# A change to a kernel

A Trainium2 kernel in raw Bass. Each change is traced through the code before it is run; then its result is given, and at the end why.

## The inputs

From the reference program:

~~~python
kernel_name = 'mk_gnn_preln_d4_gnn_r16_4f8170'
~~~

The reference program's inputs, by name, type and shape:

~~~text
x: float32 [625, 512]
src: int32 [20000]
dst: int32 [20000]
edge_attr_4: float32 [20000, 4]
edge_attr_64: float32 [20000, 64]
edge_attr_8: float32 [20000, 8]
edge_type_8: int32 [20000]
edge_weight: float32 [20000]
L0_gnn_W: float32 [512, 1024]
L0_gnn_b: float32 [512]
L1_gnn_basis0: float32 [4, 512, 512]
L1_gnn_comp0: float32 [8, 4]
L1_gnn_bias0: float32 [512]
L1_gnn_loop0: float32 [512, 512]
L1_gnn_basis1: float32 [4, 512, 512]
L1_gnn_comp1: float32 [8, 4]
L1_gnn_bias1: float32 [512]
L1_gnn_loop1: float32 [512, 512]
L2_gnn_W_up0: float32 [128, 128]
L2_gnn_W_up1: float32 [128, 128]
L2_gnn_W_mlp1: float32 [8, 64]
L2_gnn_W_mlp2: float32 [64, 64]
L2_gnn_W_mlp3: float32 [64, 64]
L2_gnn_W_mlp4: float32 [64, 512]
L2_gnn_W_out0: float32 [256, 128]
L2_gnn_W_out1: float32 [256, 128]
L3_gnn_W1: float32 [1088, 512]
L3_gnn_b1: float32 [512]
L3_gnn_W2: float32 [512, 512]
L3_gnn_b2: float32 [512]
L3_gnn_W3: float32 [1024, 512]
L3_gnn_b3: float32 [512]
L3_gnn_W4: float32 [512, 512]
L3_gnn_b4: float32 [512]
L3_gnn_gamma: float32 [512]
L3_gnn_beta: float32 [512]
~~~

## The kernel

This version passes the check below. Parts that the changes do not touch are left out, as marked.

~~~python
import numpy as np
import concourse.bass as bass
from concourse import mybir
from contextlib import ExitStack
FP32 = mybir.dt.float32
BF16 = mybir.dt.bfloat16
FP16 = mybir.dt.float16
I32 = mybir.dt.int32
U32 = mybir.dt.uint32
ALU = mybir.AluOpType
ACT = mybir.ActivationFunctionType
AX = mybir.AxisListType
P = 128
NODES, D, EDGES = 625, 512, 20000
NB, BN = 5, 125
EP = 125
EC = EDGES // EP
TG = 4
SG = TG * P
RING = 4
NG = (EDGES + NB * (SG - 1)) // SG
# ... lines 22 to 24 left out
A64, A8, SMALL, SRC, DST = 0, 64, 72, 77, 78
Y, WEIGHT = 0, 4
RELS, BASES = 8, 4
MUL, HID = 128, 64
CELL = 16
# ... lines 30 to 33 left out
PT = 2 * NI
# ... lines 35 to 37 left out
COEFS = 2 * BASES
# ... lines 39 to 43 left out
    def __init__(self, nc, args, out):
        self.nc, self.inp, self.out = nc, args, out
        self.keep = ExitStack()
    def sb(self, name, shape, dt=FP32, ctx=None):
        return (ctx or self.keep).enter_context(self.nc.sbuf_tensor(name, shape, dt))
def constants(pg):
    nc = pg.nc
    pg.iota_free = pg.sb("iota_free", [P, P])
    pg.iota_src = pg.sb("iota_src", [P, PW], FP16)
    pg.iota_lane = pg.sb("iota_lane", [P, PT], BF16)
    pg.iota16 = pg.sb("iota16", [P, P], BF16)
    pg.lane_no = pg.sb("lane_no", [P, 1])
    pg.ident = pg.sb("ident", [P, P])
    pg.ones = pg.sb("ones", [P, P])
    pg.ident16 = pg.sb("ident16", [P, P], BF16)
    pg.before = pg.sb("before", [P, P])
    pg.ln2 = pg.sb("ln2", [P, 1])
    pg.record = pg.sb("slot_record", [P, NT, 4])
    pg.src_row = pg.sb("src_row", [P, NT], U32)
    pg.dst_in_block = pg.sb("dst_in_block", [P, NT])
    pg.block_of_tile = pg.sb("block_of_tile", [P, NT])
    pg.block_of_group = pg.sb("block_of_group", [1, NG], I32)
    pg.slot_row = pg.sb("slot_row", [EP, EC], U32)
    pg.x = pg.sb("x", [BN, NB, D])
    pg.h_room = pg.sb("h", [P, NB, D])
    pg.h = pg.h_room[0:BN, :, :]
    pg.hT = pg.sb("hT", [P, D // P, NODES])
    pg.sorted = nc.dram_tensor("sorted_records", [NT * P, RECORD], FP32).ap()
    pg.pair_keep, pg.pair_once = ExitStack(), ExitStack()
    pg.pairs = pg.sb("pairs", [P, NB, COEFS + 1, PW], ctx=pg.pair_keep)
    pg.edge_record = pg.sb("edge_record", [P, LANDED, RECORD], ctx=pg.pair_keep)
    pg.pair_src = pg.sb("pair_src", [P, PT], ctx=pg.pair_once)
    pg.pair_cell = pg.sb("pair_cell", [P, PT, CELL], BF16, pg.pair_once)
    pg.pair_high = pg.sb("pair_high", [P, PT, COEFS + 1], BF16, pg.pair_once)
    pg.pair_rest = pg.sb("pair_rest", [P, PT, COEFS], FP16, pg.pair_once)
    pg.pair_lane = pg.sb("pair_lane", [EP, EC], ctx=pg.pair_once)
    pg.pair_tile = pg.sb("pair_tile", [EP, EC], ctx=pg.pair_once)
    pg.key_part = pg.sb("key_part", [EP, 2, EC], ctx=pg.pair_once)
    pg.weight_part = pg.sb("weight_part", [EP, 3, EC], ctx=pg.pair_once)
    pg.late_ends = pg.sb("late_ends", [EP, EC - EARLY, 2], ctx=pg.pair_once)
    pg.column_of_item = pg.sb("column_of_item", [1, NI], I32, pg.pair_once)
    room = pg.pairs[:, :, :, :].rearrange("p s n d -> p (s n d)")
    late, rank, empty = (EC - EARLY) * RECORD, EC * BUCKETS, NT * RECORD // 5
    pg.late_record = room[0:EP, 0:late].rearrange("p (j r) -> p j r", r=RECORD)
    pg.bucket_rank = room[0:EP, late:late + rank].rearrange("p (b j) -> p b j", j=EC)
    pg.blank = room[:, late + rank:late + rank + empty]
    halves = room[0:EP, late + rank + empty:late + rank + empty + rank].bitcast(BF16)
    pg.first_in_row = halves[:, 0:rank].rearrange("p (b j) -> p b j", j=EC)
    pg.bucket_mine = halves[:, rank:2 * rank].rearrange("p (b j) -> p b j", j=EC)
    used = late + rank + empty + rank
    pg.bucket_slot = room[0:EP, used:used + rank].rearrange("p (j b) -> p j b", b=BUCKETS)
    pg.emptied = pg.keep.enter_context(nc.semaphore("emptied"))
    pg.x_in = pg.keep.enter_context(nc.semaphore("x_in"))
    pg.record_in = pg.keep.enter_context(nc.semaphore("late_record_in"))
    pg.scattered = pg.keep.enter_context(nc.semaphore("record_scattered"))
    pg.arrived = [pg.keep.enter_context(nc.semaphore(f"arrived{b}")) for b in range(RING * TG)]
    pg.landed = [0] * (RING * TG)
    with nc.semaphore("filled") as filled, nc.Block() as block:
# ... lines 102 to 123 left out
def place_edges(pg):
    nc = pg.nc
    with ExitStack() as ctx:
        edge_values = pg.h_room[0:EP, :, :].rearrange("p b d -> p (b d)")[:, 0:14 * EC].rearrange("p (n j) -> p n j", j=EC)
        src, rel, dst, block_of, in_block, sub, low, weight, key1, slot, unit = (edge_values[:, n, :] for n in range(11))
# ... lines 129 to 194 left out
        def _(act):
            def fill(to, value):
                parts, size = to.shape
# ... lines 198 to 234 left out
            def link(ins):
                done[0] += 1
                ins.then_inc(sem["chain"], 1)
                dve.wait_ge(sem["chain"], done[0])
# ... lines 239 to 338 left out
def order_pairs(pg):
    nc = pg.nc
    with ExitStack() as ctx:
# ... lines 342 to 346 left out
        room = pg.h_room[:, :, :].rearrange("p b d -> p (b d)")
        masks = room[:, 0:RELS * PT].rearrange("p (r t) -> p r t", t=PT)
        rel, weight = (room[:, (RELS + n) * PT:(RELS + n + 1) * PT] for n in range(2))
        low = room[:, (RELS + 2) * PT:(RELS + 2) * PT + PT // 2].bitcast(BF16)
# ... lines 351 to 354 left out
        pg.minus_src = room_T[:, PT * COEFS:PT * (COEFS + 1)]
        coef = room_T[:, 0:PT * COEFS].rearrange("p (t n) -> p t n", n=COEFS)
        slots_ps = ctx.enter_context(nc.psum_tensor("pair_slots_ps", [P, 3, 512], FP32))
        lanes_hot, keys_hot, weights_hot, free, zeroed, placed, comp_in, chain = (
            ctx.enter_context(nc.semaphore(n)) for n in (
# ... lines 360 to 375 left out
        def _(pe):
            pe.sem_inc(free, 4)
# ... lines 378 to 396 left out
        def _(act):
# ... lines 398 to 407 left out
            pairs = pg.pairs[:, :, :, :].rearrange("p s n d -> p (s n d)")
            size = pairs.shape[1] // 4
# ... lines 410 to 413 left out
        def _(dve):
            done = [0]
            def link(ins):
                done[0] += 1
                ins.then_inc(chain, 1)
                dve.wait_ge(chain, done[0])
# ... lines 420 to 475 left out
def build_pairs(pg):
    nc = pg.nc
    ROUND = 4
    with ExitStack() as ctx:
        src_hot = pg.sb("src_hot", [P, 2, 2, PW], BF16, ctx)
        src_off = pg.sb("src_off", [P, PW], FP16, ctx)
        high = pg.sb("cell_high", [P, 2, 2, COEFS + 1, CELL], BF16, ctx)
        rest = pg.sb("cell_rest", [P, 2, 2, COEFS, CELL], FP16, ctx)
        ps = [ctx.enter_context(nc.psum_tensor(f"pairs_ps{h}", [P, 6, 256], FP32)) for h in range(2)]
        first_hot, off_made, second_hot, cells_made, used, added = (
            ctx.enter_context(nc.semaphore(f"pairs_{n}"))
# ... lines 487 to 495 left out
        def _(pe):
            pe.sem_inc(used, 2)
            with pe.Fori(0, NI // 2) as i:
                for h in range(2):
# ... lines 500 to 502 left out
                    for k in range(2):
# ... lines 504 to 507 left out
                        for sb in range(NB):
# ... lines 509 to 512 left out
                            last = nc.tensor.matmul(ps[h][:, sb, 0:COEFS * CELL], hot,
# ... lines 514 to 517 left out
        def _(pool):
            with pool.Fori(0, NI // 2) as i:
                for h in range(2):
# ... lines 521 to 524 left out
                    for to, of in ((high, pg.pair_high), (rest, pg.pair_rest)):
# ... lines 526 to 531 left out
        def _(act):
            act.sem_inc(second_hot, 1)
            with act.Fori(0, NI // 2) as i:
                for h in range(2):
                    g = 2 * i + h
                    act.wait_ge(second_hot, g + 1)
                    nc.scalar.activation(src_off[:, :], pg.iota_src[:, :], ACT.Abs,
                                         bias=pg.minus_src[:, bass.ds(2 * g + 1, 1)]).then_inc(off_made, 1)
                    act.wait_ge(off_made, g + 1)
                    act.wait_ge(used, g + 1)
                    nc.scalar.activation(src_hot[:, h, 1, :], src_off[:, :], ACT.Relu, bias=pg.ones[:, 0:1],
                                         scale=-1.0).then_inc(second_hot, 1)
            act.wait_ge(pg.record_in, 16)
            for n, column in enumerate((SRC, DST)):
                nc.scalar.copy(pg.edge_record[0:EP, 0:EC - EARLY, column], pg.late_ends[:, :, n])
        @block.vector
        def _(dve):
# ... lines 549 to 552 left out
            def add(g, h):
# ... lines 554 to 557 left out
                into = pg.pairs[:, :, :, bass.ds(at, CELL)]
                nc.vector.tensor_tensor(into, into, ps[h][:, 0:NB, 0:(COEFS + 1) * CELL]
                                        .rearrange("p s (n d) -> p s n d", d=CELL), ALU.add).then_inc(added, 1)
            dve.sem_inc(added, 2)
# ... lines 562 to 565 left out
                    add(ROUND * i + h, h % 2)
            operand(NI - 1, 1)
            add(NI - 2, 0)
            add(NI - 1, 1)
    pg.pair_once.close()
def gather_sems(pg, ctx, tag, ring=2):
    nc = pg.nc
    sems = {n: ctx.enter_context(nc.semaphore(f"{tag}_{n}")) for n in ("idx_copied", "gather_free", "passed")}
    sems["arrived"] = pg.arrived
    sems["before"] = list(pg.landed)
# ... lines 576 to 582 stand in the diff
        mv = pg.sb(f"{tag}_mv", [BN, NB, 2], ctx=ctx)
        sd = pg.sb(f"{tag}_sd", [BN, NB], ctx=ctx)
# ... lines 585 to 593 stand in the diff
            for b in range(NB):
                last = nc.vector.bn_stats(out=stats[:, b, :], in_=pg.x[:, b, :])
            last.then_inc(chain, 1)
            dve.wait_ge(chain, 1)
            for b in range(NB):
                last = nc.vector.bn_aggr(out=mv[:, b, :], in_=stats[:, b, :])
            last.then_inc(chain, 1)
            dve.wait_ge(chain, 2)
            nc.vector.tensor_scalar(sd[:, :], mv[:, :, 1], EPS, None, ALU.add).then_inc(var, 1)
            dve.wait_ge(root, 1)
            nc.vector.reciprocal(rs[:, :], sd[:, :]).then_inc(chain, 1)
# ... lines 605 to 613 stand in the diff
            nc.scalar.sqrt(sd[:, :], sd[:, :]).then_inc(root, 1)
            act.wait_ge(scaled, 1)
# ... lines 616 to 627 stand in the diff
                pe.wait_ge(normed, b + 1)
                if b >= 2:
                    pe.wait_ge(taken, b - 1)
                for f in range(D // P):
                    last = nc.tensor.transpose(ps[b % 2][:, f, 0:BN], pg.h[:, b, f * P:(f + 1) * P],
                                               pg.ident[0:BN, 0:BN])
                last.then_inc(turned, 1)
def transpose_nodes(pg, tag, src, dst, blocks_of_columns):
    nc = pg.nc
    with ExitStack() as ctx:
        ps = [ctx.enter_context(nc.psum_tensor(f"{tag}_ps{i}", [P, 4, P], FP32)) for i in range(2)]
        turned, taken = (ctx.enter_context(nc.semaphore(f"{tag}_{n}")) for n in ("turned", "taken"))
        block = ctx.enter_context(nc.Block())
        steps = [(b, f0) for b in range(NB) for f0 in range(0, blocks_of_columns, 4)]
        @block.tensor
        def _(pe):
            for n, (b, f0) in enumerate(steps):
                if n >= 2:
                    pe.wait_ge(taken, n - 1)
                for f in range(4):
                    last = nc.tensor.transpose(ps[n % 2][:, f, 0:BN], src[:, b, (f0 + f) * P:(f0 + f + 1) * P],
                                               pg.ident[0:BN, 0:BN])
                last.then_inc(turned, 1)
        @block.vector
        def _(dve):
            for n, (b, f0) in enumerate(steps):
                dve.wait_ge(turned, n + 1)
                nc.vector.tensor_copy(dst[:, f0:f0 + 4, b * BN:(b + 1) * BN], ps[n % 2][:, :, 0:BN]).then_inc(taken, 1)
def row_on_all(row, partitions):
    return row.rearrange("(a n) -> a n", a=1).broadcast_to([partitions, row.shape[0]])
def weight_rows(w):
    return w.rearrange("(f p) n -> p f n", p=P)
def node_stage(pg, tag, loads, products, finish, scalar_finish=None):
    nc = pg.nc
    with ExitStack() as ctx:
        ps = [ctx.enter_context(nc.psum_tensor(f"{tag}_ps{i}", [P, D], FP32)) for i in range(2)]
        loaded, made, taken, chain, half, given = (ctx.enter_context(nc.semaphore(f"{tag}_{n}"))
                                                   for n in ("loaded", "made", "taken", "chain", "half", "given"))
        block = ctx.enter_context(nc.Block())
        @block.sync
        def _(sp):
            for to, src in loads:
                sp.dma_start(to, src).then_inc(loaded, 16)
            sp.wait_ge(loaded, 16 * len(loads))
        @block.tensor
        def _(pe):
            pe.wait_ge(loaded, 16 * len(loads))
            for b in range(NB):
                if b >= 2:
                    pe.wait_ge(taken, b - 1)
                products(b, ps[b % 2]).then_inc(made, 1)
        @block.vector
        def _(dve):
            done = [0]
            def link(ins):
                done[0] += 1
                ins.then_inc(chain, 1)
                dve.wait_ge(chain, done[0])
            dve.wait_ge(loaded, 16 * len(loads))
            for b in range(NB):
                dve.wait_ge(made, b + 1)
                finish(b, ps[b % 2][0:BN, :], link).then_inc(taken, 1)
def accumulate(nc, out, pairs):
    for n, (lhsT, rhs) in enumerate(pairs):
        last = nc.tensor.matmul(out, lhsT, rhs, start=(n == 0), stop=(n == len(pairs) - 1))
    return last
def nodes_of(b):
    return slice(b * BN, (b + 1) * BN)
def pair_columns(pg, sb, n, b):
    return pg.pairs[0:BN, sb, n, b * P:(b + 1) * P]
def neighbor_mean(pg, total):
    nc = pg.nc
    with ExitStack() as ctx:
        count = pg.sb("count0", [BN, NB], ctx=ctx)
        share = pg.sb("share0", [BN, NB], ctx=ctx)
        ps = [ctx.enter_context(nc.psum_tensor(f"mean_ps{n}", [P, D], FP32)) for n in range(2)]
        count_ps = ctx.enter_context(nc.psum_tensor("count_ps", [P, D], FP32))
        made, taken, chain = (ctx.enter_context(nc.semaphore(f"mean_{n}")) for n in ("made", "taken", "chain"))
        block = ctx.enter_context(nc.Block())
        @block.tensor
        def _(pe):
            for b in range(NB):
                accumulate(nc, count_ps[:, b:b + 1],
                           [(pair_columns(pg, sb, COEFS, b), pg.ones[0:BN, 0:1]) for sb in range(NB)])\
                    .then_inc(made, 1)
            for b in range(NB):
                if b >= 2:
                    pe.wait_ge(taken, b - 1)
                accumulate(nc, ps[b % 2][:, :], [(pair_columns(pg, sb, COEFS, b), pg.h[:, sb, :])
# ... lines 717 to 722 stand in the diff
            nc.vector.reciprocal(share[:, :], count[:, :]).then_inc(chain, 1)
            dve.wait_ge(chain, 2)
            for b in range(NB):
                dve.wait_ge(made, NB + b + 1)
                nc.vector.tensor_scalar(total[:, b, :], ps[b % 2][0:BN, :], share[:, b:b + 1], None,
                                        ALU.mult).then_inc(taken, 1)
def normalize0(pg):
    normalize(pg, "n0")
def layer0(pg):
    nc = pg.nc
    with ExitStack() as ctx:
        totalT = pg.sb("total0T", [P, 4, NODES], ctx=ctx)
        with ExitStack() as early:
            total = pg.sb("total0", [BN, NB, D], ctx=early)
            neighbor_mean(pg, total)
            transpose_nodes(pg, "t0", total, totalT, 4)
        w = pg.sb("w0", [P, 8, D], ctx=ctx)
        bias = pg.sb("bias0", [BN, D], ctx=ctx)
        def products(b, ps):
            return accumulate(nc, ps[0:BN, :], [(pg.hT[:, f, nodes_of(b)], w[:, f, :]) for f in range(4)]
                              + [(totalT[:, f, nodes_of(b)], w[:, 4 + f, :]) for f in range(4)])
        def finish(b, ps, link):
            link(nc.vector.tensor_tensor(pg.x[:, b, :], pg.x[:, b, :], ps, ALU.add))
# ... lines 746 to 784 stand in the diff
                ctx.enter_context(nc.semaphore(f"attr_{n}")) for n in (
                    "high_made", "low_made", "turned_made", "turned_taken", "stored", "chunk_read", "small_made", "small_taken",
                    "small_stored"))
            landed = [ctx.enter_context(nc.semaphore(f"attr_landed{n}")) for n in range(2)]
        block = ctx.enter_context(nc.Block())
        def chunk(n):
# ... lines 791 to 803 stand in the diff
                    sp.wait_ge(chunk_read, n - 1)
# ... lines 805 to 839 stand in the diff
                pool.wait_ge(pg.record_in, 16)
# ... lines 841 to 858 stand in the diff
                    pe.wait_ge(turned_taken, u)
                for t in range(UT):
# ... lines 861 to 893 stand in the diff
                    if n >= 1:
                        pe.wait_ge(small_taken, n)
                    for s in range(sets.start, sets.stop):
                        last = nc.tensor.transpose(attr_ps[:, s % 4, :], small[:, s, :, :].rearrange("p t a -> p (t a)"),
                                                   pg.ident[:, :])
                    last.then_inc(small_made, 1)
        @block.scalar
        def _(act):
            def take(u):
                act.wait_ge(turned_made, u + 1)
# ... lines 904 to 923 stand in the diff
            done = [0]
            def link(ins):
# ... lines 926 to 945 stand in the diff
                    link(nc.vector.tensor_copy(small[:, :, :, :].rearrange("p s t a -> p (s t) a")[:, at, :],
# ... lines 947 to 972 stand in the diff
        body(g, g, g)
    with eng.Fori(1, NG // RING - 1) as i:
        for r in range(RING):
            body(RING * i + r, r, RING)
    for r in range(RING):
        body(NG - RING + r, r, NG - RING + r)
def message_pass(pg, tag, tableU, total):
    nc = pg.nc
    M = 8 * MUL
    LAST = NG - 1
    HALF = SG // 2
    with ExitStack() as ctx:
# ... lines 985 to 1003 left out
        (zeroed, loaded, parts_made, cleared, hot_ready, scattered, layer_made, layer_done, low_made,
         tp_ready, t2_ready, q_chain, msg_dve, msg_act, added) = (
            ctx.enter_context(nc.semaphore(f"u_{n}")) for n in (
                "zeroed", "loaded", "parts_made", "cleared", "hot_ready", "scattered", "layer_made",
                "layer_done", "low_made", "tp_ready", "t2_ready", "q_chain", "msg_dve", "msg_act", "added"))
        attr_in = [ctx.enter_context(nc.semaphore(f"u_attr_in{h}")) for h in range(2)]
# ... lines 1010 to 1013 left out
        def _(sp):
            sp.sem_inc(layer_made, 6)
            sp.wait_ge(zeroed, 4)
            for to, src in ((w1, "W_mlp1"), (w2, "W_mlp2"), (w3, "W_mlp3")):
                rows = pg.inp[f"L2_gnn_{src}"].shape[0]
                for n in range(2):
                    sp.dma_start(to[n * rows:(n + 1) * rows, n * HID:(n + 1) * HID],
                                 pg.inp[f"L2_gnn_{src}"]).then_inc(loaded, 16)
            for n in range(2):
                sp.dma_start(w4[n * HID:(n + 1) * HID, n, :], pg.inp["L2_gnn_W_mlp4"]).then_inc(loaded, 16)
# ... lines 1024 to 1031 left out
        def _(pool):
            free, arrived, earlier = sems["gather_free"], sems["arrived"], sems["before"]
            idx_copied, passed = sems["idx_copied"], sems["passed"]
            def gather_rows(g, r):
                pool.wait_ge(free, (g + 1) * TG)
                pool.sem_inc(passed, 1)
                nc.gpsimd.tensor_copy(idx[:, r, :], pg.src_row[:, bass.ds(g * TG, TG)]).then_inc(idx_copied, 1)
                pool.wait_ge(idx_copied, g + 1)
                pool.sem_inc(passed, 1)
# ... lines 1041 to 1059 left out
        def _(pe):
# ... lines 1061 to 1067 left out
            def path_weights(g, h, k):
                cols = slice((k % 2) * P, (k % 2 + 1) * P)
                if k == 0:
                    pe.wait_ge(low_made, g + 1)
                high, low = upper(hid3[:, h, cols]), hid3_low[:, h, cols]
# ... lines 1073 to 1126 left out
        def _(dve):
            def hid3_low_part(g, h):
                dve.wait_ge(layer_done, 3 * g + 3)
                nc.vector.tensor_tensor(hid3_low[:, h, :], hid3[:, h, :], upper(hid3[:, h, :]),
                                        ALU.subtract).then_inc(low_made, 1)
# ... lines 1132 to 1137 left out
            def paths(g, r, k, more):
# ... lines 1139 to 1167 left out
                if k == TG - 1:
                    dve.wait_ge(msg_dve, t + 1 + TG)
                    dve.sem_inc(sems["gather_free"], TG)
# ... lines 1171 to 1183 left out
            dve.sem_inc(sems["gather_free"], RING * TG)
            dve.sem_inc(msg_dve, TG)
            dve.sem_inc(scattered, 2 * TG)
# ... lines 1187 to 1200 left out
def layer2(pg):
# ... lines 1202 to 1204 left out
    with ExitStack() as ctx:
        total = pg.sb("total2", [BN, NB, 8 * MUL], ctx=ctx)
        with ExitStack() as up:
# ... lines 1208 to 1226 left out
            with nc.semaphore("up_out") as stored, nc.Block() as block:
# ... lines 1228 to 1246 left out
        def finish(b, ps, link):
            link(nc.vector.scalar_tensor_tensor(out=pg.x[:, b, 0:MUL], in0=ps[:, 0:MUL], scalar=float(scale),
                                                in1=pg.x[:, b, 0:MUL], op0=ALU.mult, op1=ALU.add))
            link(nc.vector.scalar_tensor_tensor(out=pg.x[:, b, 0:MUL], in0=p4_ps[b % 2][0:BN, 0:MUL],
                                                scalar=float(scale / np.sqrt(3.0)), in1=pg.x[:, b, 0:MUL],
                                                op0=ALU.mult, op1=ALU.add))
            xv = pg.x[:, b, MUL:D].rearrange("p (u m) -> p m u", m=3)
            return nc.vector.scalar_tensor_tensor(out=xv, in0=ps[:, MUL:D].rearrange("p (m u) -> p m u", m=3),
                                                  scalar=float(scale), in1=xv, op0=ALU.mult, op1=ALU.add)
# ... lines 1256 to 1259 left out
def dst_rows(pg):
    nc = pg.nc
    pg.dst_row = nc.dram_tensor("dst_row", [NG, SG], BF16).ap()
    with ExitStack() as ctx:
        turned = pg.sb("dst_turned", [P, 2, P], BF16, ctx)
        ps = ctx.enter_context(nc.psum_tensor("dst_ps", [P, 2, P], FP32))
        made, taken, stored = (ctx.enter_context(nc.semaphore(f"dst_{n}")) for n in ("made", "taken", "stored"))
# ... lines 1267 to 1286 left out
def edge_mlp_pass(pg, table_src, by_dst, w_attr, w_attr_rest, w2, bias2, total):
    nc = pg.nc
    UNITS = 2 * NG
    AHEAD = 4
    with ExitStack() as ctx:
# ... lines 1292 to 1298 left out
        first = pg.sb("e_first", [P, 2, 4, SG], ctx=ctx)
# ... lines 1300 to 1308 left out
        (cleared, hot_ready, scattered, hotT_ready, dst_ready, pre_ready, grown1, clamped1, act1_chain, den1_ready,
         mish1_ready, low1, two_ready, two_biased, grown2, clamped2, act2_chain, den2_ready, mish2_ready,
         low2, added) = (
            ctx.enter_context(nc.semaphore(f"e_{n}")) for n in (
# ... lines 1313 to 1337 left out
        def _(pool):
# ... lines 1339 to 1350 left out
            def low_of_first(n, r, u):
                pool.wait_ge(mish1_ready, n + 1 + 2)
                full = first[:, r % 2, 2 * u:2 * u + 2, :]
# ... lines 1354 to 1377 left out
        def _(pe):
            def first_layer(n, g, r, u):
# ... lines 1380 to 1388 left out
                for i in range(2):
                    f = 2 * u + i
                    cols = slice(f * P, (f + 1) * P)
# ... lines 1392 to 1402 left out
            def second_layer(n, g, r, u, i):
# ... lines 1404 to 1407 left out
                pairs = []
                for f in range(4):
                    high, low = upper(first[:, r % 2, f, tile]), first_low[:, r % 2, f, tile]
# ... lines 1411 to 1437 left out
        def _(act):
# ... lines 1439 to 1446 left out
            def square1(n, u):
                act.wait_ge(clamped1, n + 1)
                nc.scalar.activation(act1[:, u, :, :], act1[:, u, :, :], ACT.Square,
                                     bias=pg.ones[:, 0:1]).then_inc(act1_chain, 1)
            def square2(n, u):
                act.wait_ge(clamped2, n + 1)
                nc.scalar.activation(act2[:, u, :, :], act2[:, u, :, :], ACT.Square,
                                     bias=pg.ones[:, 0:1]).then_inc(act2_chain, 1)
            def log1(n, u):
                act.wait_ge(act1_chain, 2 * n + 1)
                nc.scalar.activation(act1[:, u, :, :], act1[:, u, :, :], ACT.Ln,
                                     bias=pg.ones[:, 0:1]).then_inc(act1_chain, 1)
            def log2(n, u):
                act.wait_ge(act2_chain, 2 * n + 1)
                nc.scalar.activation(act2[:, u, :, :], act2[:, u, :, :], ACT.Ln,
                                     bias=pg.ones[:, 0:1]).then_inc(act2_chain, 1)
            def share1(n, u):
                act.wait_ge(act1_chain, 2 * n + 2)
                nc.scalar.activation(act1[:, u, :, :], act1[:, u, :, :], ACT.Exp, scale=-1.0,
                                     bias=pg.ln2[:, 0:1]).then_inc(den1_ready, 1)
            def share2(n, u):
                act.wait_ge(act2_chain, 2 * n + 2)
                nc.scalar.activation(act2[:, u, :, :], act2[:, u, :, :], ACT.Exp, scale=-1.0,
                                     bias=pg.ln2[:, 0:1]).then_inc(den2_ready, 1)
# ... lines 1471 to 1679 left out
        def finish(b, ps, link):
            link(nc.vector.tensor_tensor(e[:, b, :], pg.h[:, b, :], ps, ALU.add))
            return nc.vector.tensor_tensor(e[:, b, :], e[:, b, :], rows["b4"][:, :], ALU.add)
# ... lines 1683 to 1701 left out
                def link(ins):
                    done[0] += 1
                    ins.then_inc(chain, 1)
                    dve.wait_ge(chain, done[0])
# ... lines 1706 to 1729 left out
    pg = Program(nc, args, out)
# ... lines 1731 to 1752 left out
~~~

## The check

Each version is built for the chip and then run in the instruction-level simulator with its race detector on. The run must end, and the outputs must be finite and agree with the reference within bounds. A version can fail by a data race, a semaphore race, a deadlock, NaN or inf, wrong values, a read of memory that it has not written, or a refusal by the build. The simulator fills memory that was never written with NaN and refuses most reads of bytes that still belong to an earlier tile. The race detector takes semaphore waits and drains, with what follows from them, as order. Queue order serves between TensorE's matmuls and transposes, except in the row-tile case below; on another engine it does not order a compute instruction's write after an earlier compute instruction's read, whatever the distance. It also counts as data races, when nothing orders them, two engines on one PSUM bank and 32-partition quadrant, reads included; two matmuls from different row tiles of one tiling mode into one bank and quadrant; and two Pool instructions in which different Q7 cores both read or both write the same 16 partitions, the cores being counted from each operand's start partition. A wait on an engine's compute instruction covers its earlier compute instructions. Most reads of SBUF or PSUM bytes last written under another tensor's name are refused, padding included.

## Change 1, to the kernel above

~~~diff
--- before.py
+++ after.py
@@ -576,7 +576,7 @@
     for b in range(ring * TG):
         pg.landed[b] += 16 * (NG // ring)
     return sems
-def normalize(pg, tag, h_table=None):
+def normalize(pg, tag, h_table=None, room=None):
     nc = pg.nc
     with ExitStack() as ctx:
         stats = pg.sb(f"{tag}_stats", [BN, NB, 6], ctx=ctx)
@@ -585,9 +585,9 @@
         rs = pg.sb(f"{tag}_rs", [BN, NB], ctx=ctx)
         nmr = pg.sb(f"{tag}_nmr", [BN, NB], ctx=ctx)
         ps = [ctx.enter_context(nc.psum_tensor(f"{tag}_ps{i}", [P, D // P, P], FP32)) for i in range(2)]
-        chain, var, root, scaled, normed, turned, taken, stored = (
+        chain, var, root, scaled, normed, turned, high_made, taken, stored = (
             ctx.enter_context(nc.semaphore(f"{tag}_{n}"))
-            for n in ("chain", "var", "root", "scaled", "normed", "turned", "taken", "stored"))
+            for n in ("chain", "var", "root", "scaled", "normed", "turned", "high_made", "taken", "stored"))
         block = ctx.enter_context(nc.Block())
         @block.vector
         def _(dve):
@@ -605,9 +605,16 @@
             dve.wait_ge(chain, 3)
             nc.vector.scalar_tensor_tensor(out=nmr[:, :], in0=mv[:, :, 0], scalar=-1.0, in1=rs[:, :],
                                            op0=ALU.mult, op1=ALU.mult).then_inc(scaled, 1)
-            for b in range(NB):
-                dve.wait_ge(turned, b + 1)
-                nc.vector.tensor_copy(pg.hT[:, :, b * BN:(b + 1) * BN], ps[b % 2][:, :, 0:BN]).then_inc(taken, 1)
+            if room is None:
+                for b in range(NB):
+                    dve.wait_ge(turned, b + 1)
+                    nc.vector.tensor_copy(pg.hT[:, :, nodes_of(b)], ps[b % 2][:, :, 0:BN]).then_inc(taken, 1)
+            else:
+                conv_weight_low(pg, room, dve, 0)
+                for b in range(NB):
+                    dve.wait_ge(high_made, b + 1)
+                    nc.vector.tensor_tensor(hT_parts(pg)[:, 1, :, nodes_of(b)], ps[b % 2][:, :, 0:BN],
+                                            hT_parts(pg)[:, 0, :, nodes_of(b)], ALU.subtract).then_inc(taken, 1)
         @block.scalar
         def _(act):
             act.wait_ge(var, 1)
@@ -616,12 +623,21 @@
             for b in range(NB):
                 nc.scalar.activation(pg.h[:, b, :], pg.x[:, b, :], ACT.Relu, bias=nmr[:, b:b + 1],
                                      scale=rs[:, b:b + 1]).then_inc(normed, 1)
+            if room is not None:
+                conv_weight_high(pg, room, act, 0)
+                for b in range(NB):
+                    act.wait_ge(turned, b + 1)
+                    nc.scalar.copy(hT_parts(pg)[:, 0, :, nodes_of(b)], ps[b % 2][:, :, 0:BN]).then_inc(high_made, 1)
         @block.sync
         def _(sp):
             if h_table is not None:
                 sp.wait_ge(normed, NB)
                 sp.dma_start(h_table.rearrange("(b p) d -> p b d", p=BN), pg.h[:, :, :]).then_inc(stored, 16)
                 sp.wait_ge(stored, 16)
+            if room is not None:
+                load_conv_weight(pg, room, sp, 0)
+                for c in range(CONVS):
+                    sp.dma_start(room.bias[:, c, :], row_on_all(pg.inp[f"L1_gnn_bias{c}"], BN)).then_inc(room.bias_in, 16)
         @block.tensor
         def _(pe):
             for b in range(NB):
@@ -717,6 +733,8 @@
                                                  for sb in range(NB)]).then_inc(made, 1)
         @block.vector
         def _(dve):
+            for n in range(BASES):
+                split_pairs(pg, n)
             dve.wait_ge(made, NB)
             nc.vector.tensor_scalar(count[:, :], count_ps[0:BN, 0:NB], 1.0, None, ALU.max).then_inc(chain, 1)
             dve.wait_ge(chain, 1)
@@ -746,39 +764,72 @@
             return nc.vector.tensor_tensor(pg.x[:, b, :], pg.x[:, b, :], bias[:, :], ALU.add)
         node_stage(pg, "w0s", [(w[:, :, :], weight_rows(pg.inp["L0_gnn_W"])),
                                (bias[:, :], row_on_all(pg.inp["L0_gnn_b"], BN))], products, finish)
-def relation_conv(pg, c):
+CONVS = 2
+UT = 2 * TG
+class ConvRoom:
+    def __init__(self, pg, ctx):
+        nc = pg.nc
+        self.full = pg.sb("conv_w", [P, 4, D], ctx=ctx)
+        self.parts = pg.sb("conv_w_parts", [P, 2, 2, 4, D], BF16, ctx)
+        self.spare = pg.pairs[:, :, COEFS, :]
+        self.mixed = self.spare[:, :, 0:D].bitcast(BF16).rearrange("p n (a d) -> p n a d", a=2)
+        self.bias = pg.sb("conv_bias", [BN, CONVS, D], ctx=ctx)
+        self.w_in, self.w_high, self.w_split, self.w_read, self.bias_in = (
+            ctx.enter_context(nc.semaphore(f"conv_{n}")) for n in ("w_in", "w_high", "w_split", "w_read", "bias_in"))
+def load_conv_weight(pg, room, sp, m):
+    c, k = divmod(m, BASES + 1)
+    src = pg.inp[f"L1_gnn_loop{c}"] if k == 0 else pg.inp[f"L1_gnn_basis{c}"][k - 1, :, :]
+    if m >= 1:
+        sp.wait_ge(room.w_split, m)
+    sp.dma_start(room.full[:, :, :], weight_rows(src)).then_inc(room.w_in, 16)
+def conv_weight_high(pg, room, act, m):
+    act.wait_ge(room.w_in, 16 * (m + 1))
+    if m >= 2:
+        act.wait_ge(room.w_read, m - 1)
+    pg.nc.scalar.copy(room.parts[:, m % 2, 0, :, :], room.full[:, :, :]).then_inc(room.w_high, 1)
+def conv_weight_low(pg, room, dve, m):
+    dve.wait_ge(room.w_high, m + 1)
+    pg.nc.vector.tensor_tensor(room.parts[:, m % 2, 1, :, :], room.full[:, :, :], room.parts[:, m % 2, 0, :, :],
+                               ALU.subtract).then_inc(room.w_split, 1)
+def three_products(high_a, low_a, high_b, low_b):
+    return [(high_a, high_b), (high_a, low_b), (low_a, high_b)]
+def pair_high(pg, n):
+    return pg.pairs[0:BN, :, n, :].bitcast(BF16)[..., 1::2]
+def pair_low(pg, n):
+    return pg.pairs[0:BN, :, n, :].bitcast(BF16)[..., 0::2]
+def split_pairs(pg, n):
+    return pg.nc.vector.tensor_tensor(pair_low(pg, n), pg.pairs[0:BN, :, n, :], pair_high(pg, n), ALU.subtract)
+def hT_parts(pg):
+    return pg.hT[:, :, :].rearrange("p f n -> p (f n)").bitcast(BF16).rearrange("p (a f n) -> p a f n", a=2, f=4)
+def relation_conv(pg, c, room):
     nc = pg.nc
-    UT = 2 * TG
     UNITS = NT // UT
     STEPS = BASES * NB
     CU = LANDED // (2 * UT)
     CHUNKS = (UNITS + CU - 1) // CU
     SETS = NT // 16
+    FIRST = c * (BASES + 1)
     with ExitStack() as ctx:
-        w = pg.sb(f"rc{c}_w", [P, 2, 4, D], ctx=ctx)
-        bias = pg.sb(f"rc{c}_bias", [BN, D], ctx=ctx)
-        mix_room = pg.sb(f"rc{c}_mixed", [P, NB, D], ctx=ctx)
-        mixed = mix_room[0:BN, :, :]
+        mixed, bias, hT = room.mixed, room.bias[:, c, :], hT_parts(pg)
         out_ps = [ctx.enter_context(nc.psum_tensor(f"rc{c}_out{b}", [P, D], FP32)) for b in range(NB)]
         mix_ps = [ctx.enter_context(nc.psum_tensor(f"rc{c}_mix{n}", [P, D], FP32)) for n in range(2)]
-        bias_in, w_read, mix_made, mix_taken, mix_read, out_made, chain = (
+        mix_made, mix_high, mix_taken, mix_read, out_made, chain, h_made, turned_h, h_high, h_taken = (
             ctx.enter_context(nc.semaphore(f"rc{c}_{n}")) for n in
-            ("bias_in", "w_read", "mix_made", "mix_taken", "mix_read", "out_made", "chain"))
-        w_in = [ctx.enter_context(nc.semaphore(f"rc{c}_w_in{n}")) for n in range(2)]
+            ("mix_made", "mix_high", "mix_taken", "mix_read", "out_made", "chain", "h_made", "turned_h", "h_high",
+             "h_taken"))
         if c == 1:
             pg.attr_parts = nc.dram_tensor("attr_parts", [NG, P, SG], BF16).ap()
             pg.attr8T = nc.dram_tensor("attr8T", [NT, SMALL - A8, P], FP32).ap()
             landing = pg.edge_record
             place = pg.sb("place", [P, NT], ctx=ctx)
             filled = pg.sb("filled_slot", [P, NT], ctx=ctx)
-            room = pg.h_room[:, :, :].rearrange("p b d -> p (b d)")
+            h_room = pg.h_room[:, :, :].rearrange("p b d -> p (b d)")
             size = NT * (SMALL - A8)
-            small = room[:, 0:size].rearrange("p (s t a) -> p s t a", s=SETS, t=16)
-            halves = room[:, size:size + UT * P].bitcast(BF16)
+            small = h_room[:, 0:size].rearrange("p (s t a) -> p s t a", s=SETS, t=16)
+            halves = h_room[:, size:size + UT * P].bitcast(BF16)
             parts = halves[:, 0:UT * P].rearrange("p (t n a) -> p t n a", t=UT, n=2)
             turned = halves[:, UT * P:2 * UT * P]
-            small_turned = mix_room[:, :, :].rearrange("p b d -> p (b d)")[:, 0:SETS * P]\
-                .rearrange("p (s e) -> p s e", e=P)
+            small_turned = room.spare[:, :, 0:D].rearrange("p n (s e) -> p n s e", e=P)
             attr_ps = ctx.enter_context(nc.psum_tensor("attr_ps", [P, 4, P], FP32))
             halves_ps = attr_ps[:, :, :].rearrange("p f e -> p (f e)").bitcast(BF16)
             high_made, low_made, turned_made, turned_taken, stored, chunk_read, small_made, small_taken, small_stored = (
@@ -791,13 +842,11 @@
             return slice(n * CU * UT, min((n + 1) * CU, UNITS) * UT)
         def rounds():
             return [slice(4 * n, min(4 * n + 4, SETS)) for n in range((SETS + 3) // 4)]
+        def units_of(n):
+            after = lambda i: i + (i > NB) + (i > 2 * NB)
+            return range(after(n), after(n + 1))
         @block.sync
         def _(sp):
-            def load(k):
-                src = pg.inp[f"L1_gnn_loop{c}"] if k == 0 else pg.inp[f"L1_gnn_basis{c}"][k - 1, :, :]
-                if k >= 2:
-                    sp.wait_ge(w_read, k - 1)
-                sp.dma_start(w[:, k % 2, :, :], weight_rows(src)).then_inc(w_in[k % 2], 16)
             def land(n):
                 rows = pg.sorted.rearrange("(t p) r -> p t r", p=P)
                 if n >= 2:
@@ -805,35 +854,29 @@
                 at = n % 2 * CU * UT
                 sp.dma_start(landing[:, at:at + chunk(n).stop - chunk(n).start, :], rows[:, chunk(n), :])\
                     .then_inc(landed[n % 2], 16)
-            load(0)
-            load(1)
-            sp.dma_start(bias[:, :], row_on_all(pg.inp[f"L1_gnn_bias{c}"], BN)).then_inc(bias_in, 16)
-            if c == 1:
+            if c == 0:
+                for m in range(1, BASES + 2):
+                    load_conv_weight(pg, room, sp, m)
+            else:
+                load_conv_weight(pg, room, sp, FIRST + 1)
                 sp.wait_ge(pg.scattered, 16 * EC)
                 land(0)
                 land(1)
-            load(2)
-            load(3)
-            if c == 1:
+                load_conv_weight(pg, room, sp, FIRST + 2)
                 for u in range(UNITS):
                     sp.wait_ge(turned_taken, u + 1)
                     sp.dma_start(pg.attr_parts[2 * u:2 * u + 2, :, :].rearrange("g r e -> r g e"),
                                  turned[:, :].rearrange("p (g e) -> p g e", g=2)).then_inc(stored, 16)
-                    if u == NB - 1:
-                        load(4)
                     if u % CU == CU - 1 and u // CU + 2 < CHUNKS:
                         land(u // CU + 2)
+                    if u in (0, NB):
+                        load_conv_weight(pg, room, sp, FIRST + 3 + u // NB)
                 for n, sets in enumerate(rounds()):
                     sp.wait_ge(small_taken, n + 1)
                     sp.dma_start(pg.attr8T.rearrange("(s t) a e -> (t a) s e", t=16)[:, sets, :],
-                                 small_turned[:, sets, :]).then_inc(small_stored, 16)
+                                 small_turned[:, n, 0:sets.stop - sets.start, :]).then_inc(small_stored, 16)
                 sp.wait_ge(stored, 16 * UNITS)
                 sp.wait_ge(small_stored, 16 * len(rounds()))
-            else:
-                load(4)
-            sp.wait_ge(bias_in, 16)
-            for n in range(2):
-                sp.wait_ge(w_in[n], 16 * ((BASES + 2 - n) // 2))
         @block.gpsimd
         def _(pool):
             if c == 0:
@@ -841,18 +884,20 @@
                 scatter_records(pg, range(EARLY, EC))
         @block.tensor
         def _(pe):
+            def weight_products(m, nodes):
+                w = room.parts[:, m % 2, :, :, :]
+                return [pair for f in range(4) for pair in three_products(hT[:, 0, f, nodes], hT[:, 1, f, nodes],
+                                                                          w[:, 0, f, :], w[:, 1, f, :])]
             def mix(k, sb):
                 n = k * NB + sb
                 if sb == 0:
-                    pe.wait_ge(w_in[(k + 1) % 2], 16 * ((k + 1) // 2 + 1))
+                    pe.wait_ge(room.w_split, FIRST + k + 2)
                 if n >= 2:
                     pe.wait_ge(mix_taken, n - 1)
-                last = accumulate(nc, mix_ps[n % 2][0:BN, :], [(pg.hT[:, f, nodes_of(sb)], w[:, (k + 1) % 2, f, :])
-                                                               for f in range(4)])
-                last.then_inc(mix_made, 1)
+                accumulate(nc, mix_ps[n % 2][0:BN, :], weight_products(FIRST + k + 1, nodes_of(sb))).then_inc(mix_made, 1)
                 if sb == NB - 1:
                     pe.wait_ge(mix_made, n + 1)
-                    pe.sem_inc(w_read, 1)
+                    pe.sem_inc(room.w_read, 1)
             def turn(u):
                 pe.wait_ge(low_made, u + 1)
                 if u >= 1:
@@ -861,33 +906,43 @@
                     last = nc.tensor.transpose(halves_ps[:, t * P:(t + 1) * P],
                                                parts[:, t, :, :].rearrange("p n a -> p (n a)"), pg.ident16[:, :])
                 last.then_inc(turned_made, 1)
-            pe.wait_ge(w_in[0], 16)
+            pe.wait_ge(room.w_split, FIRST + 1)
             for b in range(NB):
-                for f in range(4):
-                    last = nc.tensor.matmul(out_ps[b][0:BN, :], pg.hT[:, f, nodes_of(b)], w[:, 0, f, :],
-                                            start=(f == 0), stop=False)
-            last.then_inc(w_read, 1)
+                for i, (lhsT, rhs) in enumerate(weight_products(FIRST, nodes_of(b))):
+                    last = nc.tensor.matmul(out_ps[b][0:BN, :], lhsT, rhs, start=(i == 0), stop=False)
+            last.then_inc(room.w_read, 1)
             for sb in range(NB):
                 mix(0, sb)
             for k in range(BASES):
+                high, low = pair_high(pg, c * BASES + k), pair_low(pg, c * BASES + k)
                 for sb in range(NB):
                     pe.wait_ge(mix_taken, k * NB + sb + 1)
+                    end = k == BASES - 1 and sb == NB - 1
                     for b in range(NB):
-                        last = nc.tensor.matmul(out_ps[b][0:BN, :],
-                                                pg.pairs[0:BN, sb, c * BASES + k, b * P:b * P + BN],
-                                                mixed[:, sb, :], start=False,
-                                                stop=(k == BASES - 1 and sb == NB - 1))
-                        if k == BASES - 1 and sb == NB - 1:
+                        cols = slice(b * P, b * P + BN)
+                        trio = three_products(high[:, sb, cols], low[:, sb, cols], mixed[0:BN, sb, 0, :],
+                                              mixed[0:BN, sb, 1, :])
+                        for i, (lhsT, rhs) in enumerate(trio):
+                            last = nc.tensor.matmul(out_ps[b][0:BN, :], lhsT, rhs, start=False, stop=(end and i == 2))
+                        if end:
                             last.then_inc(out_made, 1)
                     if k < BASES - 1:
                         last.then_inc(mix_read, 1)
                     if c == 1:
-                        turn(k * NB + sb)
+                        for u in units_of(k * NB + sb):
+                            turn(u)
                     if k < BASES - 1:
                         mix(k + 1, sb)
-            if c == 1:
-                for u in range(STEPS, UNITS):
-                    turn(u)
+            if c == 0:
+                for b in range(NB):
+                    pe.wait_ge(h_made, b + 1)
+                    if b >= 2:
+                        pe.wait_ge(h_taken, b - 1)
+                    for f in range(4):
+                        last = nc.tensor.transpose(mix_ps[b % 2][:, f * P:f * P + BN], pg.h[:, b, f * P:(f + 1) * P],
+                                                   pg.ident[0:BN, 0:BN])
+                    last.then_inc(turned_h, 1)
+            else:
                 pe.wait_ge(turned_taken, UNITS)
                 pe.wait_ge(chunk_read, CHUNKS)
                 for n, sets in enumerate(rounds()):
@@ -904,20 +959,30 @@
                 if u >= 1:
                     act.wait_ge(stored, 16 * u)
                 nc.scalar.copy(turned[:, :], halves_ps[:, :]).then_inc(turned_taken, 1)
+            conv_weight_high(pg, room, act, FIRST + 1)
             for n in range(STEPS):
                 if c == 1 and n >= NB:
-                    take(n - NB)
+                    for u in units_of(n - NB):
+                        take(u)
                 act.wait_ge(mix_made, n + 1)
                 if n >= NB:
                     act.wait_ge(mix_read, n - NB + 1)
-                nc.scalar.copy(mixed[:, n % NB, :], mix_ps[n % 2][0:BN, :]).then_inc(mix_taken, 1)
-            if c == 1:
-                for u in range(STEPS - NB, UNITS):
-                    take(u)
-                act.wait_ge(out_made, NB)
+                nc.scalar.copy(mixed[0:BN, n % NB, 0, :], mix_ps[n % 2][0:BN, :]).then_inc(mix_high, 1)
+                if n % NB == 2 and FIRST + n // NB + 2 < CONVS * (BASES + 1):
+                    conv_weight_high(pg, room, act, FIRST + n // NB + 2)
+            if c == 0:
+                for b in range(NB):
+                    act.wait_ge(turned_h, b + 1)
+                    nc.scalar.copy(hT[:, 0, :, nodes_of(b)],
+                                   mix_ps[b % 2][:, :].rearrange("p (f n) -> p f n", f=4)[:, :, 0:BN])\
+                        .then_inc(h_high, 1)
+            else:
+                for n in range(STEPS - NB, STEPS):
+                    for u in units_of(n):
+                        take(u)
                 for n, sets in enumerate(rounds()):
                     act.wait_ge(small_made, n + 1)
-                    nc.scalar.copy(small_turned[:, sets, :], attr_ps[:, 0:sets.stop - sets.start, :])\
+                    nc.scalar.copy(small_turned[:, n, 0:sets.stop - sets.start, :], attr_ps[:, 0:sets.stop - sets.start, :])\
                         .then_inc(small_taken, 1)
         @block.vector
         def _(dve):
@@ -926,20 +991,25 @@
                 done[0] += 1
                 ins.then_inc(chain, 1)
                 dve.wait_ge(chain, done[0])
-            if c == 1:
-                for n in range(CHUNKS):
-                    at = chunk(n)
-                    first = n % 2 * CU * UT
-                    tiles = landing[:, first:first + at.stop - at.start, :]
+            def mixed_low(n):
+                dve.wait_ge(mix_high, n + 1)
+                nc.vector.tensor_tensor(mixed[0:BN, n % NB, 1, :], mix_ps[n % 2][0:BN, :], mixed[0:BN, n % NB, 0, :],
+                                        ALU.subtract).then_inc(mix_taken, 1)
+                if n % NB == 2 and FIRST + n // NB + 2 < CONVS * (BASES + 1):
+                    conv_weight_low(pg, room, dve, FIRST + n // NB + 2)
+            def unit(u):
+                n = u // CU
+                at, first = chunk(n), n % 2 * CU * UT
+                tiles = landing[:, first:first + at.stop - at.start, :]
+                if u % CU == 0:
                     dve.wait_ge(landed[n % 2], 16 * (n // 2 + 1))
-                    for u in range(at.start // UT, at.stop // UT):
-                        if u >= 1:
-                            dve.wait_ge(turned_made, u)
-                        x = tiles[:, (u - n * CU) * UT:(u - n * CU + 1) * UT, 0:A8]
-                        nc.vector.tensor_copy(parts[:, :, 0, :], x).then_inc(high_made, 1)
-                        dve.wait_ge(high_made, u + 1)
-                        nc.vector.tensor_tensor(parts[:, :, 1, :], x, parts[:, :, 0, :],
-                                                ALU.subtract).then_inc(low_made, 1)
+                if u >= 1:
+                    dve.wait_ge(turned_made, u)
+                x = tiles[:, (u - n * CU) * UT:(u - n * CU + 1) * UT, 0:A8]
+                nc.vector.tensor_copy(parts[:, :, 0, :], x).then_inc(high_made, 1)
+                dve.wait_ge(high_made, u + 1)
+                nc.vector.tensor_tensor(parts[:, :, 1, :], x, parts[:, :, 0, :], ALU.subtract).then_inc(low_made, 1)
+                if (u + 1) * UT == at.stop:
                     nc.vector.tensor_copy(pg.record[:, at, :], tiles[:, :, SMALL:SMALL + 4])
                     nc.vector.tensor_copy(pg.src_row[:, at], tiles[:, :, SRC])
                     nc.vector.tensor_copy(place[:, at], tiles[:, :, DST])
@@ -947,26 +1017,49 @@
                                                tiles[:, :, A8:SMALL]))
                     dve.wait_ge(low_made, at.stop // UT)
                     dve.sem_inc(chunk_read, 1)
+            conv_weight_low(pg, room, dve, FIRST + 1)
+            for n in range(NB):
+                mixed_low(n)
+            for n in range(STEPS):
+                if c == 0 and n % NB == 0:
+                    split_pairs(pg, BASES + n // NB)
+                if c == 1:
+                    for u in units_of(n):
+                        unit(u)
+                if n + NB < STEPS:
+                    mixed_low(n + NB)
+            if c == 1:
                 link(nc.vector.tensor_scalar(filled[:, :], place[:, :], 0.0, None, ALU.is_gt))
                 link(nc.vector.scalar_tensor_tensor(out=place[:, :], in0=pg.block_of_tile[:, :], scalar=-float(BN),
                                                     in1=place[:, :], op0=ALU.mult, op1=ALU.add))
                 link(nc.vector.tensor_tensor(place[:, :], place[:, :], filled[:, :], ALU.mult))
                 nc.vector.tensor_scalar(pg.dst_in_block[:, :], place[:, :], -1.0, None, ALU.add)
-            dve.wait_ge(bias_in, 16)
-            for b in range(NB):
+            dve.wait_ge(room.bias_in, 16 * CONVS)
+            def finish(b):
                 dve.wait_ge(out_made, b + 1)
                 if c == 0:
-                    link(nc.vector.tensor_tensor(pg.h[:, b, :], out_ps[b][0:BN, :], bias[:, :], ALU.add))
-                    nc.vector.tensor_scalar(pg.h[:, b, :], pg.h[:, b, :], 0.0, None, ALU.max)
+                    link(nc.vector.tensor_tensor(pg.h[:, b, :], out_ps[b][0:BN, :], bias, ALU.add))
+                    nc.vector.tensor_scalar(pg.h[:, b, :], pg.h[:, b, :], 0.0, None, ALU.max).then_inc(h_made, 1)
                 else:
                     link(nc.vector.tensor_tensor(pg.x[:, b, :], pg.x[:, b, :], out_ps[b][0:BN, :], ALU.add))
-                    nc.vector.tensor_tensor(pg.x[:, b, :], pg.x[:, b, :], bias[:, :], ALU.add)
+                    nc.vector.tensor_tensor(pg.x[:, b, :], pg.x[:, b, :], bias, ALU.add)
+            def transposed_low(b):
+                dve.wait_ge(h_high, b + 1)
+                nc.vector.tensor_tensor(hT[:, 1, :, nodes_of(b)],
+                                        mix_ps[b % 2][:, :].rearrange("p (f n) -> p f n", f=4)[:, :, 0:BN],
+                                        hT[:, 0, :, nodes_of(b)], ALU.subtract).then_inc(h_taken, 1)
+            for b in range(NB):
+                finish(b)
+                if c == 0 and b >= 1:
+                    transposed_low(b - 1)
+            if c == 0:
+                transposed_low(NB - 1)
 def layer1(pg):
-    normalize(pg, "n1")
-    for c in range(2):
-        relation_conv(pg, c)
-        if c == 0:
-            transpose_nodes(pg, "t1", pg.h, pg.hT, 4)
+    with ExitStack() as ctx:
+        room = ConvRoom(pg, ctx)
+        normalize(pg, "n1", room=room)
+        for c in range(CONVS):
+            relation_conv(pg, c, room)
     pg.pair_keep.close()
 def four_at_a_time(eng, body):
     for g in range(RING):
~~~

### Trace

1. Diff in order.
- `normalize` gains `room` and `high_made`. With a room, ACT writes a bf16 high half of hT and DVE the low half; `conv_weight_high/low(…, 0)`, the load of m=0 and two bias DMAs are added.
- `neighbor_mean`: DVE runs `split_pairs` for n=0..3.
- `ConvRoom`: `full`, bf16 `parts` in two slots, `bias`, `spare`/`mixed` inside `pg.pairs[:, :, COEFS, :]`, and five semaphores.
- `relation_conv`: three bf16 products per fp32 one, `mixed` as high (ACT) and low (DVE), units spread by `units_of`, and for c=0 h transposed through `mix_ps`. `small_turned` moves into `spare`; the ACT `out_made` wait and the final SP waits go.
- `layer1`: one room over both convolutions, no `transpose_nodes`.

2. Space. Old: w 16384 + bias 2048 + mix_room 10240 = 28672 bytes per partition. New: full 8192 + parts 2·2·4·512·2 = 16384 + bias 4096 = 28672. The c=1 peak is unchanged. n1 adds only its small statistics beside the room. PSUM for c=1: 5 + 2 + 1 = 8 banks; n1 uses 2.

3. `split_pairs`. The output is the even bf16 half of each fp32 word; inputs are that word and its odd half. Is the high half kept? Yes: only the low two bytes change, so truncated high plus rounded remainder replaces the word. Each element overwrites only its own word. Both SBUF inputs start at partition 0, and an fp32 input excludes packed mode. In `neighbor_mean` PE reads only index COEFS=8 while DVE writes 0..3. In c=0 DVE writes 4..7 while PE reads 0..3 and `mixed` sits in index 8. The bytes are disjoint, and the readers of the split planes stand in later blocks. `count_ps` reads index 8 before layer1 overwrites it.

4. hT views. 4·625 fp32 = 5000 bf16 = 2·4·625. Offsets such as f·625 can be odd, giving 2-byte addresses; the Trainium skill's SBUF page allows an operand to start at a multiple of its element size. A step of 2 in the pair lhsT stays on partition dim 0 with a legal element step.

5. `normalize`, b=0: PE `turned`=1, ACT copies ps[0], `high_made`=1; DVE waits for it, subtracts, `taken`=1. At b=2 PE waits `taken`≥1, which follows both readers of ps[0]. ACT and DVE therefore never share a bank unordered. ACT's high(0) waits w_in 16, DVE's low(0) waits w_high 1, and SP loads unconditionally. No cycle. The bias DMAs outlive the block, but `dve.wait_ge(room.bias_in, 16 * CONVS)` requires 32, the full count of both.

6. Weight rotation. Load m waits w_split≥m, so low(m-1) and, through w_high, high(m-1) have read `full`. Only one w_in DMA is in flight. High(m) waits w_read≥m-1, i.e. matrices 0..m-2 are read.
- c=0: high/low 1 first; at n=2,7,12,17 come 2,3,4,5. SP loads 1..5.
- n=2: high(2) needs w_read 1, given by the loop products. n=17: high(5) needs 4: loop plus k=0,1,2.
- After c=0 w_read=5 and w_split=6.
- c=1: 6, then 7,8,9 at n=2,7,12; n=17 would be 10 and is skipped. High(7) needs w_read 6, raised by the loop products of m=5, whose slot 1 it overwrites.

7. Does PE wait for a split that depends on PE? mix(1,0), in step 0, needs w_split FIRST+3, done in mixed_low(2). That needs mix n=2, issued in the initial mix(0,·) loop. For later k, mix(k+1,0) needs the split from n=5k+2, issued in the preceding k pass. Closed.

8. `mixed`. At n=5 ACT waits mix_read≥1, which PE gives after reading slot 0, having waited mix_taken≥1. DVE's low write follows mix_high. PE's mix n waits mix_taken n-1, so both ACT and DVE have finished with ps n-2. At n=19 mix_read 15 is needed, and k=0..2 give 15. This closes write-after-read on both halves and the mix banks.

9. Units. NG=22555//512=44; NT=44·4=176, given that a group is four tiles, and UNITS=22. `after` sends 5→5, 6→7, 10→11, 11→13, 20→22, so steps 5 and 10 carry two units and all 22 are covered once.
- Step 0: DVE unit 0, PE turn 0, ACT take 0 at n=5, SP store then load 8, whose w_split 8 came at n=2.
- Step 5: DVE unit 5, then unit 6 waits turned_made 6. PE turn(5) waits turned_taken 5, given by ACT at the head of n=9, behind n=8, which needs mix n=8, which needs mix_taken 7 from DVE step 1. PE turn(6) waits turned_taken 6, given by ACT at n=10, whose stored wait of 80 is met by store 4. Only then does DVE enter mixed_low(10). No cycle.
- SP's load 9 comes at u=5, taken at n=10, before high(9) at n=12. It waits w_split 9, given at mixed_low(7).
- Step 19: unit 21; ACT takes 17..21 after its loop.

10. Chunks. LANDED is in left-out lines. The printed formula asks land(2) to wait for chunk_read 1, raised by DVE when the chunk's last unit is finished, after low_made and the linked copy. DVE reaches that unit about five steps before ACT takes it, so SP waits on something already under way. A land at u=9, for instance, precedes the unit that needs it.

11. `small_turned` covers the bytes of `mixed`. The removed ACT wait on out_made once protected them. Does anything replace it? ACT waits small_made n+1, incremented by a PE transpose issued after every product; matmuls complete in program order according to the Trainium skill's TensorE page. Thus mixed has been read, and its DVE writes precede mix_taken 20. SETS=11 gives 3 rounds, within the 5 planes of [4,128]. SP waits for small_stored before leaving. Both views belong to tensor `pairs`.

12. c=0 tail. DVE: finish(0), finish(1), transposed_low(0), finish(2), and so on. PE b=2 waits h_made 3 and h_taken 1, both reachable. At b=0 and b=1 both mix banks are free because mix_taken reached 20. ACT's hT write waits turned_h, behind all PE reads of hT. DVE follows h_high. Transposes fill columns f·128..f·128+124 on 128 partitions, exactly the columns read.

13. Accumulation. Each out bank has one start, at i==0, and every later matmul uses start=False. Both moving operands are 512 columns. Dropping low·low and rounding the lows costs about 2^-16 relative, the same split used for the edge layers. The bounds are unprinted, so a small numerical risk remains.

14. Weighing. No fault follows from the printed lines. The riskiest new access is `small_turned` over `mixed`, closed by `act.wait_ge(small_made, n + 1)`. Next are the double units at steps 5 and 10, whose waits run backwards in time. Precision and left-out constants are the residual risk; the forecast is a pass.

Verdict before the run: it passes the check (chance of passing: 85 in 100).

### Result

The version passed the check. It also gave the right result on a Trainium2 chip.

## Why change 1 passed

A near version deadlocked:

~~~text
DeadlockException: Deadlock detected!
simulate(): machine quiescent with 33 timeline(s) still parked — deadlock:
  core 0 I-2902: parked on SemWait { wait: SyncWait { sync_type: semaphore, id: 208, ant_name: Some("attr_turned_taken"), wait_mode: sem_ge_imm, wait_value: Some(1), wait_reg: None }, receive_overhead_ns: 0 }
  core 0 I-3113: parked on SemWait { wait: SyncWait { sync_type: semaphore, id: 206, ant_name: Some("attr_low_made"), wait_mode: sem_ge_imm, wait_value: Some(1), wait_reg: None }, receive_overhead_ns: 29 }
[cut]
~~~

From that version to this one:

~~~diff
--- before.py
+++ after.py
@@ -863,4 +863,5 @@
                 land(0)
                 land(1)
+                load_conv_weight(pg, room, sp, FIRST + 2)
                 for u in range(UNITS):
                     sp.wait_ge(turned_taken, u + 1)
@@ -869,6 +870,6 @@
                     if u % CU == CU - 1 and u // CU + 2 < CHUNKS:
                         land(u // CU + 2)
-                    if u in (0, NB, 2 * NB):
-                        load_conv_weight(pg, room, sp, FIRST + 2 + u // NB)
+                    if u in (0, NB):
+                        load_conv_weight(pg, room, sp, FIRST + 3 + u // NB)
                 for n, sets in enumerate(rounds()):
                     sp.wait_ge(small_taken, n + 1)
~~~

In convolution 1, `FIRST` is 5. ACT reaches `conv_weight_high(pg, room, act, FIRST + n // NB + 2)` for matrix 7 at n=2, and that call waits for `room.w_in` at 16·8. ACT gives the first `turned_taken` only in `take(0)`, at n=5. Load 7 must therefore not stand behind `sp.wait_ge(turned_taken, u + 1)`.

The passing version issues `load_conv_weight(pg, room, sp, FIRST + 2)` before the unit loop. Its own wait, `w_split` 7, is met by DVE's opening `conv_weight_low(pg, room, dve, FIRST + 1)`. Load 8 follows unit 0 (taken at n=5, needed at n=7). Load 9 follows unit 5 (taken at n=10, needed at n=12).

The near version put load 7 at u=0. The message shows a wait on `attr_turned_taken` for 1, which matches SP, and one on `attr_low_made` for 1, which matches PE in `turn(0)`. The links between are cut from the message but follow from the code: ACT waits for `w_in`, and DVE waits for `w_high` inside `mixed_low(2)`, ahead of `unit(0)`, so `low_made` stays 0. The circle itself is SP and ACT: SP waits for `turned_taken` and ACT for `w_in`; DVE and PE are held up behind it. The deciding rule comes from the code: each engine runs its waits in program order.

The trace in hindsight. Two remarks on timing in it are false. Step 10 says that DVE reaches a unit about five steps before ACT takes it. Five is only the difference in loop index: DVE runs `unit` in step n, just before `mixed_low(n + NB)`, and ACT takes that unit at n + NB. SP's wait for `chunk_read` is safe because `turned_taken` for a unit follows its `low_made`, after which DVE has only its copies left to do. Step 9 says "Only then" of `mixed_low(10)`, but DVE enters it after `unit(6)`, which needs `turned_made` 6 from `turn(5)` and not `turn(6)`. The forecast rests mainly on steps 6 to 9. Their counts hold on recount: loads 8 and 9, `w_split` 8 and 9, 22 units, and double units at steps 5 and 10. The gap is load 7. Step 7 follows the split back to the mix but not to SP's load, and step 9 starts at load 8, so the line that prevents the near version's deadlock was never tested. Step 14 ranked `small_turned` riskiest instead.

Step 9's NT, step 10's chunk size and step 13's comparison with the edge layers rest on left-out lines. The pass settles the doubts about space, the double units and the numerical bounds for these inputs; the chip run also gave the right result.

To carry over. When one queue interleaves prefetches with waits on another engine's progress, check for each load that its consumer does not come, in that engine's program order, before the increment the load stands behind.
